# A change to a kernel

A Trainium2 kernel in Tile for eight cores. Each change is traced through the code before it is run; then its result is given, and at the end why.

## The inputs

From the reference program:

~~~python
kernel_name = 'mk_recurrent_d2_jaxref_r8_4d415b'
~~~

The reference program's inputs, by name, type and shape, before any split over the cores:

~~~text
L0_attn_x: bfloat16 [4, 512, 128]
L0_attn_global_token: bfloat16 [1, 1, 128]
L0_attn_qkv_w: bfloat16 [384, 128]
L0_attn_proj_w: bfloat16 [128, 128]
L0_attn_proj_b: bfloat16 [128]
L0_ffn_router_weight: bfloat16 [8, 128]
L0_ffn_router_bias: bfloat16 [8]
L0_ffn_gate_up_proj: bfloat16 [8, 128, 512]
L0_ffn_gate_up_bias: bfloat16 [8, 512]
L0_ffn_down_proj: bfloat16 [8, 256, 128]
L0_ffn_down_bias: bfloat16 [8, 128]
L1_attn_w_qkv: bfloat16 [3072, 128]
L1_attn_w_out: bfloat16 [128, 1024]
L1_attn_rel_bias: bfloat16 [255, 16]
L1_ffn_router_W: bfloat16 [128, 15]
L1_ffn_router_b: bfloat16 [15]
L1_ffn_sW1: bfloat16 [128, 128]
L1_ffn_sb1: bfloat16 [128]
L1_ffn_sW2: bfloat16 [128, 128]
L1_ffn_sb2: bfloat16 [128]
L1_ffn_eW1: bfloat16 [15, 128, 128]
L1_ffn_eb1: bfloat16 [15, 128]
L1_ffn_eW2: bfloat16 [15, 128, 128]
L1_ffn_eb2: bfloat16 [15, 128]
~~~

## The kernel

This version passes the check below. Parts that the changes do not touch are left out, as marked.

~~~python
import numpy as np
import ml_dtypes
from concourse import bass, mybir
F32 = mybir.dt.float32
F16 = mybir.dt.float16
BF16 = mybir.dt.bfloat16
AF = mybir.ActivationFunctionType
ALU = mybir.AluOpType
AX = mybir.AxisListType
MASK = -30000.0
GROUPS = [list(range(8))]
SILU7 = float(7.0 * 1.702 / (1.0 + np.exp(-7.0 * 1.702)))
def input_shard_spec():
    return {"L0_attn_x": (("core_a", "core_b"), None, None)}
def _consts():
    c = {}
    c["i16"] = np.eye(128, dtype=np.float16)
    j = np.zeros((128, 128), np.float16)
    for r in range(64):
        j[r, 63 - r] = 1.0
        j[64 + r, 64 + 63 - r] = 1.0
    bm = np.zeros((128, 16), np.float16)
# ... lines 23 to 29 left out
    bmpad = np.zeros((128, 4, 16), np.float16)
# ... lines 31 to 41 left out
    ka, qb = kaq[:, :, 0:513], kaq[:, :, 513:770]
# ... lines 43 to 47 left out
        ka[par, 4, 0] = MASK
# ... lines 49 to 64 left out
def kernel(tc, ins, outs):
    nc = tc.nc
    out = outs[0]
    C = {k: nc.inline_tensor(v, name="kc_" + k) for k, v in _consts().items()}
    pid = nc.partition_id()
    par = pid % 2
    bat = pid // 2
    import contextlib
    ctx = contextlib.ExitStack()
    with ctx:
        W = ctx.enter_context(tc.tile_pool(name="w", bufs=1))
        A = ctx.enter_context(tc.tile_pool(name="a", bufs=1))
        T = ctx.enter_context(tc.tile_pool(name="t", bufs=3))
        PB = ctx.enter_context(tc.tile_pool(name="pb", bufs=3, space=bass.MemoryType.PSUM))
        PM = ctx.enter_context(tc.tile_pool(name="pm", bufs=2, space=bass.MemoryType.PSUM))
        def pbig(dt=F32):
            return PB.tile([128, 1024], dt, name="big", tag="big")
        def pmm(shape=(128, 512), dt=F32):
            return PM.tile(list(shape), dt, name="mm", tag="mm")
        def th(a):
            return a.tensor if hasattr(a, "tensor") else a
        mm = nc.tensor.matmul
        V = nc.vector
        mhalf = W.tile([128, 4], F32, name="mhalf")
        V.memset(mhalf[:], -0.5)
        ones16 = W.tile([128, 256], F16, name="ones16")
        V.memset(ones16[:], 1.0)
        dummy = W.tile([128, 1], F32, name="dummy")
        nc.scalar.activation(dummy[:], mhalf[:, 0:1], AF.Exp)
        warm = pbig()
        for _ in range(20):
            mm(warm[:, 0:256], lhsT=ones16[:, 0:128], rhs=ones16[:], start=True, stop=True)
        x = ins["L0_attn_x"]
        xn_t = A.tile([128, 4, 128], BF16, name="x_nat")
# ... lines 99 to 101 left out
        def load(name, shape, src, eng=nc.sync, dt=BF16):
            t = W.tile(shape, dt, name=name)
            eng.dma_start(out=t[:], in_=src)
            return t
# ... lines 106 to 108 left out
        ka = kaq[:, 0:513]
        qb = kaq[:, 513:770]
        gT = load("gT", [128, 1], ins["L0_attn_global_token"].rearrange("a b c -> c (a b)"), nc.scalar)
# ... lines 112 to 114 left out
        bm128 = pk[:, 0:16]
        bmpad = pk[:, 16:80].rearrange("p (g m) -> p g m", g=4)
        selm = pk[:, 80:592].rearrange("p (g m) -> p g m", g=4)
        j16 = pk[:, 592:720]
        sel = load("sel", [128, 64], C["sel"][bass.ds(par, 1), :, :].rearrange("a p u -> (a p) u"), nc.gpsimd)
        bv = load("bv", [16, 16, 32], C["bv"].rearrange("p (g m) -> p g m", g=16), nc.scalar, F16)
        pw0 = load("pw0", [128, 128], ins["L0_attn_proj_w"][:, :], nc.scalar)
        gup = W.tile([128, 8, 512], BF16, name="gup")
        gsrc = ins["L0_ffn_gate_up_proj"].rearrange("e h n -> h e n")
        nc.sync.dma_start(out=gup[:, 0:4, 256:512], in_=gsrc[:, 0:4, 256:512])
        gub = W.tile([128, 8, 256], BF16, name="gub")
        nc.gpsimd.memset(gub[:], 0.0)
        gbt = th(ins["L0_ffn_gate_up_bias"])
        nc.sync.dma_start(out=gub[0:1, :, :], in_=bass.AP(gbt, 0, [[4096, 1], [512, 8], [1, 256]]))
        gbu = load("gbu", [16, 128], bass.AP(gbt, 256, [[512, 8], [128, 2], [1, 128]]))
        nc.sync.dma_start(out=gup[:, 4:8, 256:512], in_=gsrc[:, 4:8, 256:512])
        rbias = load("rbias", [128, 2, 16], bass.AP(th(ins["L1_attn_rel_bias"]), 0, [[16, 128], [127 * 16, 2], [1, 16]]))
        nc.sync.dma_start(out=gup[:, 0:4, 0:256], in_=gsrc[:, 0:4, 0:256])
        nc.sync.dma_start(out=gup[:, 4:8, 0:256], in_=gsrc[:, 4:8, 0:256])
        dwn = W.tile([128, 8, 2, 128], BF16, name="dwn")
        dsrc = ins["L0_ffn_down_proj"].rearrange("e (i p) h -> p e i h", p=128)
        for q in range(2):
            nc.sync.dma_start(out=dwn[:, 4 * q : 4 * q + 4, :, :], in_=dsrc[:, 4 * q : 4 * q + 4, :, :])
        dwb = load("dwb", [8, 128], ins["L0_ffn_down_bias"][:, :])
        pb0 = load("pb0", [128, 128], bass.AP(th(ins["L0_attn_proj_b"]), 0, [[0, 128], [1, 128]]))
        w1s = ins["L1_attn_w_qkv"].rearrange("(d w h) c -> d w h c", w=3, h=16)
        w1 = load("w1qk", [64, 2, 16, 128], w1s[:, 0:2, :, :])
        w1v = load("w1v", [64, 16, 128], w1s[:, 2, :, :])
        wo1 = load("wo1", [128, 1024], ins["L1_attn_w_out"][:, :])
        ew1 = W.tile([128, 16, 128], BF16, name="ew1")
        nc.sync.dma_start(out=ew1[:, 0:15, :], in_=ins["L1_ffn_eW1"].rearrange("e d h -> d e h"))
        nc.sync.dma_start(out=ew1[:, 15, :], in_=ins["L1_ffn_sW1"][:, :])
        rw1 = load("rw1", [128, 15], ins["L1_ffn_router_W"][:, :])
        rb1 = load("rb1", [128, 15], bass.AP(th(ins["L1_ffn_router_b"]), 0, [[0, 128], [1, 15]]))
        eb1 = W.tile([16, 128], BF16, name="eb1")
        nc.sync.dma_start(out=eb1[0:15, :], in_=ins["L1_ffn_eb1"][:, :])
        nc.sync.dma_start(out=eb1[15:16, :], in_=ins["L1_ffn_sb1"].rearrange("(a h) -> a h", a=1))
        ew2 = W.tile([128, 16, 128], BF16, name="ew2")
        nc.sync.dma_start(out=ew2[:, 0:15, :], in_=ins["L1_ffn_eW2"].rearrange("e d h -> d e h"))
        nc.sync.dma_start(out=ew2[:, 15, :], in_=ins["L1_ffn_sW2"][:, :])
        eb2 = W.tile([16, 128], BF16, name="eb2")
        nc.sync.dma_start(out=eb2[0:15, :], in_=ins["L1_ffn_eb2"][:, :])
        nc.sync.dma_start(out=eb2[15:16, :], in_=ins["L1_ffn_sb2"].rearrange("(a h) -> a h", a=1))
        wpad = W.tile([128, 2, 16, 32], BF16, name="wpad")
        V.memset(wpad[:], 0.0)
        ibf = W.tile([128, 128], BF16, name="ibf")
        V.tensor_copy(ibf[:], i16[:])
        i32 = W.tile([128, 128], F32, name="i32")
        V.tensor_copy(i32[:], i16[:])
        def lnorm(src, k, dst, nm):
            st = T.tile([128, k, 6], F32, name=nm + "st")
            mv = T.tile([128, k, 2], F32, name=nm + "mv")
            ve = T.tile([128, k], F32, name=nm + "ve")
            rs = T.tile([128, k], F32, name=nm + "rs")
# ... lines 169 to 173 left out
            nb = T.tile([128, k], F32, name=nm + "nb")
            V.scalar_tensor_tensor(nb[:], mv[:, :, 0], -1.0, rs[:], ALU.mult, ALU.mult)
            for i in range(k):
                if i % 2 == 0:
                    V.tensor_scalar(dst[:, i, :], src[:, i, :], mv[:, i, 0:1], rs[:, i : i + 1], ALU.subtract, ALU.mult)
                else:
                    nc.scalar.activation(dst[:, i, :], src[:, i, :], AF.Identity, scale=rs[:, i : i + 1], bias=nb[:, i : i + 1])
            return pw.ins
        xn32 = A.tile([128, 4, 128], F32, name="xn32")
        pow0 = lnorm(xn_t, 4, xn32, "l0")
        wp = pmm((128, 1024), BF16)
        for w in range(3):
            nc.tensor.transpose(wp[:, 128 * w : 128 * w + 128], wqkv0[:, w, :], ibf[:])
        nc.tensor.transpose(wp[:, 384:392], rw0[:], ibf[0:8, 0:8])
        nc.tensor.transpose(wp[:, 392:408], gbu[:], ibf[0:16, 0:16])
        for _ in range(12):
            mm(warm[:, 0:256], lhsT=ones16[:, 0:128], rhs=ones16[:], start=True, stop=True)
        wvk = W.tile([128, 2, 128], BF16, name="wvk")
        nc.scalar.copy(wpad[:, :, :, 0:8], wp[:, 0:256].rearrange("p (w h d) -> p w h d", w=2, h=16))
        nc.scalar.copy(wvk[:].rearrange("p a b -> p (a b)"), wp[:, 128:384])
        rw0t = W.tile([128, 8], F32, name="rw0t")
        nc.scalar.copy(rw0t[:], wp[:, 384:392])
        ubias = W.tile([128, 16], F32, name="ubias")
        V.tensor_scalar(ubias[:], wp[:, 392:408], 1.0, None, ALU.add)
        xT = A.tile([128, 513], F16, name="xT")
        xo32 = A.tile([128, 256], F32, name="xo32")
        xo16 = A.tile([128, 257], F16, name="xo16")
        xtp = pmm()
        for i in range(4):
            nc.tensor.transpose(xtp[:, 128 * i : 128 * i + 128], xn32[:, i, :], i32[:])
        nc.scalar.copy(xT[:, 0:512], xtp[:])
        V.tensor_copy(xT[:, 512:513], gT[:])
        xown = xtp[:].rearrange("c (p h u) -> c p h u", p=4, h=2)[:, :, bass.ds(par, 1), :]
        V.tensor_copy(xo32[:].rearrange("c (p h u) -> c p h u", p=4, h=1), xown)
        V.tensor_copy(xo16[:, 0:256], xo32[:])
        V.tensor_copy(xo16[:, 256:257], xo32[:, 0:1])
        kgp = pmm((128, 1))
        mm(kgp[:], lhsT=wvk[:, 0, :], rhs=gT[:], start=True, stop=True)
        kgbd = T.tile([128, 16], F16, name="kgbd")
        V.tensor_scalar(kgbd[:], bm128, kgp[:, 0:1], None, ALU.mult)
        up_ = pmm((128, 16))
        mm(up_[:], lhsT=wqkv0[:, 0, :], rhs=kgbd[:], start=True, stop=True)
        u0 = T.tile([128, 16], F16, name="u0")
        V.tensor_copy(u0[:], up_[:])
        negm0 = A.tile([128, 257], F16, name="negm0")
        va = A.tile([128, 4, 16, 32], F16, name="va")
        vg = A.tile([128, 16, 32], F16, name="vg")
        pg = A.tile([128, 257], BF16, name="pg")
        ext = W.tile([16, 768], F16, name="ext")
        xm = A.tile([128, 512], F16, name="xm")
        v1 = A.tile([128, 4, 16, 65], F16, name="v1")
        cw1 = A.tile([128, 2, 16], F32, name="cw1")
        with tc.issue_after(pow0):
# ... lines 227 to 229 left out
            nc.gpsimd.memset(va[:, :, :, 8:9], 1.0)
            nc.gpsimd.memset(pg[:], 0.0)
            nc.gpsimd.memset(ext[:], 0.0)
            nc.gpsimd.memset(xm[96:128, :], 1.0)
            nc.gpsimd.memset(v1[:, :, :, 64:65], 1.0)
            nc.gpsimd.memset(cw1[:], 1.0)
        s0p = pmm((16, 257))
        mm(s0p[:], lhsT=u0[:], rhs=xo16[:], start=True, stop=True)
        V.tensor_scalar(negm0[0:16, :], s0p[:], -1.0, 0.0, ALU.mult, ALU.min)
        qT = A.tile([128, 4, 257], F16, name="qT")
        kT = A.tile([128, 4, 513], F16, name="kT")
        def qk(g):
            kp = pbig()
            wk = wpad[:, 1, 4 * g : 4 * g + 4, :].rearrange("p a b -> p (a b)")
            wq = wpad[:, 0, 4 * g : 4 * g + 4, :].rearrange("p a b -> p (a b)")
            mm(kp[:, 0:512], lhsT=wk, rhs=xT[:, 0:512], start=True, stop=True)
            mm(kp[:, 512:513], lhsT=wk, rhs=xT[:, 512:513], start=True, stop=True)
            V.tensor_tensor(kT[:, g, :], kp[:, 0:513], ka, ALU.add)
            qp = pmm((128, 257))
            mm(qp[:], lhsT=wq, rhs=xo16[:], start=True, stop=False)
            mm(qp[:], lhsT=selm[:, g, :], rhs=negm0[:], start=False, stop=True)
            V.tensor_tensor(qT[:, g, :], qp[:], qb, ALU.add)
        def vproj():
            vp = pmm()
            for i in range(4):
                mm(vp[:, 128 * i : 128 * i + 128], lhsT=xT[:, 128 * i : 128 * i + 128], rhs=wvk[:, 1, :], start=True, stop=True)
            V.tensor_copy(va[:, :, :, 0:8], vp[:].rearrange("p (k h d) -> p k h d", k=4, h=16))
            gb = T.tile([128, 16], BF16, name="gb")
            V.tensor_copy(gb[:], gT[:].to_broadcast([128, 16]))
            vgp = pmm((16, 128))
            mm(vgp[:], lhsT=gb[:], rhs=wvk[:, 1, :], start=True, stop=True)
            V.tensor_copy(vg[0:16, :, :], bv[:])
            V.tensor_tensor(vg[0:16, :, 0:8], vgp[:].rearrange("p (h d) -> p h d", h=16), bv[:, :, 0:8], ALU.mult)
        SC = float(8 ** -0.5)
        lg_ = A.tile([128, 4, 16], F16, name="lg_")
        koff = [0, 256, 449, 578]
        kq0 = [1, 64, 128, 192]
        kw = [256, 193, 129, 65]
        def scores(g):
            pt = T.tile([128, 4, 643], BF16, name="PT", bufs=3)
            for rnd in range(2):
                sps = [pbig(), pbig()]
                wid = 449 if rnd == 0 else 194
                for kt in (2 * rnd, 2 * rnd + 1):
                    for j in range(4):
                        o = 512 * (j % 2) + koff[kt] - koff[2 * rnd]
                        mm(
                            sps[j // 2][:, o : o + kw[kt]],
                            lhsT=kT[32 * j : 32 * j + 32, g, 128 * kt : 128 * kt + 128],
                            rhs=qT[32 * j : 32 * j + 32, g, kq0[kt] : 257],
                            start=True,
                            stop=True,
                            tile_position=(32 * j, 0),
                        )
                for b in range(2):
                    nc.scalar.activation(
                        pt[:, 2 * b : 2 * b + 2, koff[2 * rnd] : koff[2 * rnd] + wid],
                        sps[b][:].rearrange("p (j c) -> p j c", j=2)[:, :, 0:wid],
                        AF.Exp,
                        scale=SC,
                    )
            return pt
        osb0 = A.tile([128, 4, 257], F32, name="osb0")
        def pv0(g, pt):
            ot = pmm((128, 257))
            mm(ot[:, 1:257], lhsT=vg[:, 4 * g : 4 * g + 4, :].rearrange("p a b -> p (a b)"), rhs=pg[:, 1:257], start=True, stop=False, skip_group_check=True)
            for kt in range(4):
                for j in range(4):
                    mm(
                        ot[32 * j : 32 * j + 32, kq0[kt] : 257],
                        lhsT=va[:, kt, 4 * g + j, :],
                        rhs=pt[:, j, koff[kt] : koff[kt] + kw[kt]],
                        start=False,
                        stop=(kt == 3),
                        skip_group_check=True,
                        tile_position=(0, 32 * j),
                    )
            V.tensor_copy(osb0[:, g, 1:257], ot[:, 1:257])
        def router(lg_ps, rb, E, k, dst, nm):
            lg = T.tile([128, 2, E], F32, name=nm + "lg")
            V.tensor_tensor(lg[:], lg_ps, rb.unsqueeze(1).to_broadcast([128, 2, E]), ALU.add)
            t8 = T.tile([128, 2, 8], F32, name=nm + "t8")
            ng = T.tile([128, 2], F32, name=nm + "ng")
            ex = T.tile([128, 2, E], F32, name=nm + "ex")
            sm = T.tile([128, 2], F32, name=nm + "sm")
# ... lines 315 to 319 left out
            rc = T.tile([128, 2], F32, name=nm + "rc")
# ... lines 321 to 324 left out
        uall = A.tile([128, 8, 512], F16, name="uall")
        acts = A.tile([128, 8, 512], F16, name="acts")
        def ffn_up(e):
            up = pmm()
            for i in range(2):
                mm(up[:, 256 * i : 256 * i + 256], lhsT=gup[:, e, 256 + 128 * i : 384 + 128 * i], rhs=xo16[:, 0:256], start=True, stop=True)
            for i in range(2):
                V.tensor_scalar(
                    uall[:, e, 256 * i : 256 * i + 256], up[:, 256 * i : 256 * i + 256], ubias[:, 2 * e + i : 2 * e + i + 1], 8.0, ALU.add, ALU.min
                )
            V.tensor_scalar(uall[:, e, :], uall[:, e, :], -6.0, None, ALU.max)
        def lgk(g):
            V.tensor_tensor(lg_[:, g, :], bmpad[:, g, :], kT[:, g, 512:513].to_broadcast([128, 16]), ALU.mult)
        qk(0)
        lg0 = pmm((128, 2, 8))
        for i in range(2):
            mm(lg0[:, i, :], lhsT=xo32[:, 128 * i : 128 * i + 128], rhs=rw0t[:], start=True, stop=True)
        cw0 = A.tile([128, 2, 8], F32, name="cw0")
        router(lg0[:], rb0[:], 8, 2, cw0, "r0")
        qk(1)
        pts = [scores(0)]
        cwt_ps = pmm((16, 256))
        for i in range(2):
            nc.tensor.transpose(cwt_ps[0:8, 128 * i : 128 * i + 128], cw0[:, i, :], i32[:])
        cwT0 = A.tile([8, 256], F16, name="cwT0")
        V.tensor_copy(cwT0[:], cwt_ps[0:8, :])
        cwd0 = nc.dram_tensor("cwd0", [8, 256], F16)
        nc.gpsimd.dma_start(out=cwd0[:, :], in_=cwT0[:])
        cwb0 = A.tile([128, 8, 256], F16, name="cwb0")
        nc.gpsimd.dma_start(out=cwb0[:], in_=bass.AP(cwd0[:, :].tensor, 0, [[0, 128], [256, 8], [1, 256]]))
        qk(2)
        pts.append(scores(1))
        qk(3)
        def ffn_ucw(e):
            uv = uall[:, e, :].rearrange("p (i n) -> p i n", i=2)
            eng = nc.gpsimd if e < 5 else V
            eng.tensor_tensor(uv, uv, cwb0[:, e : e + 1, :].to_broadcast([128, 2, 256]), ALU.mult)
        rbp = pmm((16, 256), BF16)
        nc.tensor.transpose(rbp[:, 0:128], rbias[:, 0, :], ibf[:])
        nc.tensor.transpose(rbp[:, 128:256], rbias[:, 1, :], ibf[:])
        rbl = W.tile([16, 1], F32, name="rbl")
        V.tensor_copy(rbl[:], rbp[:, 255:256])
        V.tensor_scalar(ext[:, 1:128], rbp[:, 0:127], rbl[:, 0:1], None, ALU.subtract)
        V.tensor_scalar(ext[:, 128:256], rbp[:, 128:256], rbl[:, 0:1], None, ALU.subtract)
        extd = nc.dram_tensor("extd", [16, 768], F16)
        nc.sync.dma_start(out=extd[:, :], in_=ext[:])
        bT = W.tile([128, 16, 256], F16, name="bT")
        et = extd[:, :].tensor
        nc.sync.dma_start(out=bT[0:64, :, :], in_=bass.AP(et, 1 + 192 - 64 * par, [[1, 64], [768, 16], [1, 256]]))
        nc.sync.dma_start(out=bT[64:128, :, :], in_=bass.AP(et, 1 + 64 - 64 * par, [[1, 64], [768, 16], [1, 256]]))
        nc.gpsimd.memset(bT[:, :, 0:1], 0.0)
        c0b = W.tile([16, 256], F16, name="c0b")
        V.tensor_copy(c0b[:], ext[:, bass.ds(448 * par, 256)])
        V.memset(c0b[:, 0:1], 0.0)
        c0tp = pmm((128, 2, 16), F16)
        for k in range(2):
            nc.tensor.transpose(c0tp[:, k, :], c0b[:, 128 * k : 128 * k + 128], i16[0:16, 0:16])
        c0T = W.tile([128, 2, 16], F16, name="c0T")
        V.tensor_copy(c0T[:], c0tp[:])
        gbp = pmm((128, 16), BF16)
        nc.tensor.transpose(gbp[:], eb1[:], ibf[0:16, 0:16])
        ebias = W.tile([128, 16], F32, name="ebias")
        V.tensor_copy(ebias[:], gbp[:])
        pwt = pmm((128, 128), BF16)
        nc.tensor.transpose(pwt[:], pw0[:], ibf[:])
        pwT = W.tile([128, 128], BF16, name="pwT")
        V.tensor_copy(pwT[:], pwt[:])
        xop = pmm((128, 2, 128))
        for p in range(4):
            mm(xop[64 * (p % 2) : 64 * (p % 2) + 64, p // 2, :], lhsT=sel[:], rhs=xn_t[:, p, :], start=True, stop=True)
        xo = A.tile([128, 2, 128], F32, name="xo")
        V.tensor_copy(xo[:], xop[:])
        for g in range(4):
            lgk(g)
        vproj()
        sgp = pmm((16, 257))
        for g in range(4):
            mm(sgp[:], lhsT=lg_[:, g, :], rhs=qT[:, g, :], start=(g == 0), stop=(g == 3))
        nc.scalar.activation(pg[0:16, 1:257], sgp[:, 1:257], AF.Exp, scale=SC)
        pts.append(scores(2))
        ffn_up(0)
        ffn_up(1)
        pv0(0, pts[0])
        ffn_up(2)
        pts.append(scores(3))
        for e in range(3):
            ffn_ucw(e)
        pv0(1, pts[1])
        ffn_up(3)
        ffn_up(4)
        w1k = W.tile([64, 16, 128], F16, name="w1k")
        nc.gpsimd.tensor_tensor(w1k[:], w1[:, 1, :, :], w1[:, 1, :, 127:128].to_broadcast([64, 16, 128]), ALU.subtract)
        ffn_ucw(3)
        ffn_ucw(4)
        wvp = pmm((128, 1024), BF16)
        for h in range(16):
            nc.tensor.transpose(wvp[:, 64 * h : 64 * h + 64], w1v[:, h, :], ibf[0:64, 0:64])
        wvT = W.tile([128, 1024], BF16, name="wvT")
        V.tensor_copy(wvT[:], wvp[:])
        wop = pmm((128, 1024), BF16)
        for k in range(8):
            nc.tensor.transpose(wop[:, 128 * k : 128 * k + 128], wo1[:, 128 * k : 128 * k + 128], ibf[:])
        woT = W.tile([128, 1024], BF16, name="woT")
        V.tensor_copy(woT[:], wop[:])
        pv0(2, pts[2])
        for e in range(5, 8):
            ffn_up(e)
        pv0(3, pts[3])
        for e in range(5, 8):
            ffn_ucw(e)
        def gate(e):
            gp = pbig()
            for ee in range(2):
                for i in range(2):
                    go = gp[:, 512 * ee + 256 * i : 512 * ee + 256 * i + 256]
                    mm(go, lhsT=gup[:, e + ee, 128 * i : 128 * i + 128], rhs=xo16[:, 0:256], start=True, stop=False)
                    mm(go, lhsT=gub[:, e + ee, 128 * i : 128 * i + 128], rhs=ones16[:, 0:256], start=False, stop=True)
            z = T.tile([128, 1024], F16, name="z", bufs=2)
            nc.scalar.activation(z[:], gp[:], AF.Silu, scale=1.702)
            V.tensor_scalar(z[:], z[:], SILU7, 1.0 / 1.702, ALU.min, ALU.mult)
            V.tensor_tensor(
                acts[:, e : e + 2, :].rearrange("p a b -> p (a b)"), z[:], uall[:, e : e + 2, :].rearrange("p a b -> p (a b)"), ALU.mult
            )
        def down(e):
            for i in range(2):
                for ee in range(2):
                    for k in range(2):
                        mm(
                            facc[:, 512 * i : 512 * i + 128],
                            lhsT=acts[:, e + ee, 256 * k + 128 * i : 256 * k + 128 * i + 128],
                            rhs=dwn[:, e + ee, k, :],
                            start=False,
                            stop=(e + ee == 7 and k == 1),
                            skip_group_check=True,
                        )
        gate(0)
        gate(2)
        facc = pbig()
        for i in range(2):
            mm(facc[:, 512 * i : 512 * i + 128], lhsT=cwT0[:, 128 * i : 128 * i + 128], rhs=dwb[:], start=True, stop=False, skip_group_check=True)
        down(0)
        gate(4)
        down(2)
        gate(6)
        down(4)
        down(6)
        mh = W.tile([128, 16, 128], F16, name="mh")
        for q in range(2):
            mp = pbig()
            for k in range(8):
                h = 8 * q + k
                mm(mp[:, 128 * k : 128 * k + 128], lhsT=w1[:, 0, h, :], rhs=w1k[:, h, :], start=True, stop=True)
            nc.scalar.activation(mh[:, 8 * q : 8 * q + 8, :].rearrange("p a b -> p (a b)"), mp[:], AF.Copy, scale=0.125)
        g0 = A.tile([128, 2, 128], F32, name="g0")
        nc.scalar.activation(g0[:], facc[:].rearrange("p (a b) -> p a b", a=2)[:, :, 0:128], AF.Silu)
        nc.scalar.activation(dummy[:], g0[:, 0, 0:1], AF.Exp, scale=0.0)
        V.tensor_copy(osb0[:, :, 0:1], osb0[:, :, 256:257])
        o0 = A.tile([128, 2, 128], F16, name="o0")
        for t in range(2):
            tp = pmm((128, 4, 128))
            for g in range(4):
                nc.tensor.transpose(tp[:, g, :], osb0[:, g, 128 * t : 128 * t + 128], i32[:])
            tv = tp[:].rearrange("p g (j e) -> p (g j) e", j=4)
            rc0 = T.tile([128, 16, 1], F32, name="rc0")
# ... lines 489 to 493 left out
        o0T = A.tile([128, 256], F16, name="o0T")
# ... lines 495 to 499 left out
        x1 = A.tile([128, 2, 128], F32, name="x1")
        V.tensor_tensor(x1[:], sp0[:], g0[:], ALU.mult)
        V.tensor_tensor(x1[:], x1[:], xo[:], ALU.add)
        xn1 = A.tile([128, 2, 128], F16, name="xn1")
        lnorm(x1, 2, xn1, "l1")
        x1tp = pmm((128, 256), F16)
        for t in range(2):
            nc.tensor.transpose(x1tp[:, 128 * t : 128 * t + 128], xn1[:, t, :], i16[:])
        x1T = A.tile([128, 256], F16, name="x1T")
        V.tensor_copy(x1T[:], x1tp[:])
        ev1 = A.tile([128, 8, 256], F16, name="ev1")
        with tc.collective(replica_groups=GROUPS, shared_outs=[ev1[:]], sems=1) as cc:
            (recv,) = cc.sems
            cc.remote_dma_broadcast_einops(ev1[:], x1T[:], remote_sem=recv, repeat="R p f -> S p R f")
            cc.wait_inc(recv, 16, acquire=[ev1[:]])
        xf = A.tile([128, 512], F16, name="xf")
        def spread():
            for dst, n in ((xm, 127), (xf, 128)):
                for h in range(2):
                    V.tensor_copy(
                        dst[0:n, :].rearrange("c (p h u) -> c h p u", p=4, h=2)[:, h : h + 1, :, :],
                        ev1[0:n, bass.ds(2 * bat + h, 1), :].rearrange("c h (p u) -> c h p u", p=4),
                    )
        G = []
        def gproj(q):
            gt = A.tile([128, 4, 256], F16, name=f"G{q}")
            gp = pbig()
            for k in range(4):
                mm(gp[:, 256 * k : 256 * k + 256], lhsT=mh[:, 4 * q + k, :], rhs=x1T[:], start=True, stop=True)
            if q % 2 == 0:
                nc.scalar.copy(gt[:].rearrange("p a b -> p (a b)"), gp[:])
            else:
                V.tensor_copy(gt[:].rearrange("p a b -> p (a b)"), gp[:])
            G.append(gt)
        hs = uall[:].rearrange("p e (a b) -> p (e a) b", a=2)
        def ffn1_up(e):
            hp = pbig()
            for k in range(4):
                mm(hp[:, 256 * k : 256 * k + 256], lhsT=ew1[:, e + k, :], rhs=x1T[:], start=True, stop=True)
            for k in range(4):
                nc.scalar.activation(hs[:, e + k, :], hp[:, 256 * k : 256 * k + 256], AF.Relu, bias=ebias[:, e + k : e + k + 1])
        def ffn1_cw(e):
            n = min(4, 15 - e)
            nc.gpsimd.tensor_tensor(hs[:, e : e + n, :], hs[:, e : e + n, :], cwb1[:, e : e + n, :], ALU.mult)
        g1 = A.tile([128, 2, 128], F32, name="g1")
        def ffn1_down():
            fa = pmm((128, 2, 128))
            for i in range(2):
                mm(fa[:, i, :], lhsT=cwT1[:, 128 * i : 128 * i + 128], rhs=eb2[:], start=True, stop=False)
                for e in range(16):
                    mm(fa[:, i, :], lhsT=hs[:, e, 128 * i : 128 * i + 128], rhs=ew2[:, e, :], start=False, stop=(e == 15))
            tnh = T.tile([128, 2, 128], F32, name="tnh", bufs=1)
            nc.scalar.activation(tnh[:], fa[:], AF.Tanh, scale=0.5)
            V.scalar_tensor_tensor(g1[:], tnh[:], 1.0, fa[:], ALU.add, ALU.mult)
        def vproj1(kt):
            vp = pbig()
            for k in range(2):
                mm(vp[:, 512 * k : 512 * k + 512], lhsT=xf[:, 128 * kt : 128 * kt + 128], rhs=wvT[:, 512 * k : 512 * k + 512], start=True, stop=True)
            nc.scalar.copy(v1[:, kt, :, 0:64], vp[:].rearrange("p (h d) -> p h d", h=16))
        nms = {}
        def pass1(c, t):
            if t == 0:
                nms[c] = T.tile([128, 2, 2], F16, name="nm")
            nm = nms[c]
            sp = pbig()
            for k in range(2):
                h = 2 * c + k
                so = sp[:, 512 * k : 512 * k + 512]
                mm(so, lhsT=G[h // 4][:, h % 4, 128 * t : 128 * t + 128], rhs=xm[:], start=True, stop=True)
                if t == 1:
                    mm(so[:, 0:256], lhsT=j16, rhs=bT[:, h, :], start=False, stop=True, skip_group_check=True)
            V.tensor_reduce(nm[:, t, :], sp[:].rearrange("p (k c) -> p k c", k=2), AX.X, ALU.max, negate=True)
        def maxima(c):
            nm = nms[c]
            V.tensor_copy(nm[0:1, 0, :], c0m[:, 2 * c : 2 * c + 2])
            nmp = pmm((2, 256), F16)
            for t in range(2):
                nc.tensor.transpose(nmp[:, 128 * t : 128 * t + 128], nm[:, t, :], i16[:])
            nmT = T.tile([2, 256], F16, name="nmT")
            V.tensor_copy(nmT[:], nmp[:])
            nc.sync.dma_start(out=G[c // 2][127:128, 2 * (c % 2) : 2 * (c % 2) + 2, :], in_=nmT[:])
        def c0max():
            cp = pmm((16, 512))
            gc = T.tile([128, 16], F16, name="gc", bufs=1)
            for q in range(4):
                V.tensor_copy(gc[:, 4 * q : 4 * q + 4], G[q][:, :, 0])
            mm(cp[:], lhsT=gc[:], rhs=xm[:], start=True, stop=True)
            mm(cp[:, 0:256], lhsT=i16[0:16, 0:16], rhs=c0b[:], start=False, stop=True, skip_group_check=True)
            cm = T.tile([16, 1], F16, name="cm", bufs=1)
            V.tensor_reduce(cm[:], cp[:], AX.X, ALU.max, negate=True)
            ct = pmm((1, 16), F16)
            nc.tensor.transpose(ct[:], cm[:], i16[0:16, 0:16])
            V.tensor_copy(c0m[:], ct[:])
        c0m = W.tile([1, 16], F16, name="c0m")
        ptl = {}
        def pass2(c, k):
# ... lines 596 to 604 left out
            pt = T.tile([128, 4, 256], F16, name="pt", bufs=4)
            nc.scalar.activation(pt[:].rearrange("p a b -> p (a b)"), sp[:], AF.Exp)
            ptl[h] = pt
        oT = A.tile([128, 8, 256], F16, name="oT")
        def pv1(c):
# ... lines 610 to 615 left out
            rc = T.tile([128, 4, 1], F32, name="rc1")
            opv = ops[:].rearrange("p t k d -> p (t k) d")
            V.reciprocal(rc[:], opv[:, :, 64:65])
            osb = T.tile([128, 4, 64], F16, name="osb")
# ... lines 620 to 641 left out
        cwT1 = A.tile([16, 256], F16, name="cwT1")
        nc.scalar.copy(cwT1[:], cwt1_ps[:])
        cwd1 = nc.dram_tensor("cwd1", [16, 256], F16)
        nc.sync.dma_start(out=cwd1[:, :], in_=cwT1[:])
        cwb1 = A.tile([128, 15, 256], F16, name="cwb1")
# ... lines 647 to 673 left out
        ob = A.tile([128, 2, 128], BF16, name="ob")
        for t in range(2):
            xo2 = T.tile([128, 128], F32, name="xo2", bufs=2)
            V.scalar_tensor_tensor(xo2[:], s1p[:, t, :], 0.5, g1[:, t, :], ALU.mult, ALU.mult)
            V.tensor_tensor(ob[:, t, :], xo2[:], x1[:, t, :], ALU.add)
        ev2 = [A.tile([128, 8, 128], BF16, name=f"ev2{t}") for t in range(2)]
# ... lines 680 to 685 left out
        BS = 512 * 128
# ... lines 687 to 700 left out
~~~

## The check

Each version is built for the chip and then run in the instruction-level simulator with its race detector on. The run must end, and the outputs must be finite and agree with the reference within bounds. A version can fail by a data race, a semaphore race, a deadlock, NaN or inf, wrong values, a read of memory that it has not written, or a refusal by the build. The simulator fills memory that was never written with NaN and refuses most reads of bytes that still belong to an earlier tile. Tile gives a tile its slot at its first write; tiles of one tag take their slots in the order in which the code first writes them, while other ready work may be reordered; a deadlock over slots is found when the kernel is built.

## Change 1, to the kernel above

~~~diff
--- before.py
+++ after.py
@@ -75,12 +75,14 @@
         W = ctx.enter_context(tc.tile_pool(name="w", bufs=1))
         A = ctx.enter_context(tc.tile_pool(name="a", bufs=1))
         T = ctx.enter_context(tc.tile_pool(name="t", bufs=3))
-        PB = ctx.enter_context(tc.tile_pool(name="pb", bufs=3, space=bass.MemoryType.PSUM))
-        PM = ctx.enter_context(tc.tile_pool(name="pm", bufs=2, space=bass.MemoryType.PSUM))
+        c0x = contextlib.ExitStack()
+        PB0 = c0x.enter_context(tc.tile_pool(name="pb0", bufs=2, space=bass.MemoryType.PSUM))
+        PM0 = c0x.enter_context(tc.tile_pool(name="pm0", bufs=4, space=bass.MemoryType.PSUM))
+        psum = [PB0, PM0]
         def pbig(dt=F32):
-            return PB.tile([128, 1024], dt, name="big", tag="big")
+            return psum[0].tile([128, 1024], dt, name="big", tag="big")
         def pmm(shape=(128, 512), dt=F32):
-            return PM.tile(list(shape), dt, name="mm", tag="mm")
+            return psum[1].tile(list(shape), dt, name="mm", tag="mm")
         def th(a):
             return a.tensor if hasattr(a, "tensor") else a
         mm = nc.tensor.matmul
@@ -122,12 +124,12 @@
         gup = W.tile([128, 8, 512], BF16, name="gup")
         gsrc = ins["L0_ffn_gate_up_proj"].rearrange("e h n -> h e n")
         nc.sync.dma_start(out=gup[:, 0:4, 256:512], in_=gsrc[:, 0:4, 256:512])
+        gbt = th(ins["L0_ffn_gate_up_bias"])
+        gbu = load("gbu", [16, 128], bass.AP(gbt, 256, [[512, 8], [128, 2], [1, 128]]))
+        nc.sync.dma_start(out=gup[:, 4:8, 256:512], in_=gsrc[:, 4:8, 256:512])
         gub = W.tile([128, 8, 256], BF16, name="gub")
         nc.gpsimd.memset(gub[:], 0.0)
-        gbt = th(ins["L0_ffn_gate_up_bias"])
         nc.sync.dma_start(out=gub[0:1, :, :], in_=bass.AP(gbt, 0, [[4096, 1], [512, 8], [1, 256]]))
-        gbu = load("gbu", [16, 128], bass.AP(gbt, 256, [[512, 8], [128, 2], [1, 128]]))
-        nc.sync.dma_start(out=gup[:, 4:8, 256:512], in_=gsrc[:, 4:8, 256:512])
         rbias = load("rbias", [128, 2, 16], bass.AP(th(ins["L1_attn_rel_bias"]), 0, [[16, 128], [127 * 16, 2], [1, 16]]))
         nc.sync.dma_start(out=gup[:, 0:4, 0:256], in_=gsrc[:, 0:4, 0:256])
         nc.sync.dma_start(out=gup[:, 4:8, 0:256], in_=gsrc[:, 4:8, 0:256])
@@ -141,20 +143,6 @@
         w1 = load("w1qk", [64, 2, 16, 128], w1s[:, 0:2, :, :])
         w1v = load("w1v", [64, 16, 128], w1s[:, 2, :, :])
         wo1 = load("wo1", [128, 1024], ins["L1_attn_w_out"][:, :])
-        ew1 = W.tile([128, 16, 128], BF16, name="ew1")
-        nc.sync.dma_start(out=ew1[:, 0:15, :], in_=ins["L1_ffn_eW1"].rearrange("e d h -> d e h"))
-        nc.sync.dma_start(out=ew1[:, 15, :], in_=ins["L1_ffn_sW1"][:, :])
-        rw1 = load("rw1", [128, 15], ins["L1_ffn_router_W"][:, :])
-        rb1 = load("rb1", [128, 15], bass.AP(th(ins["L1_ffn_router_b"]), 0, [[0, 128], [1, 15]]))
-        eb1 = W.tile([16, 128], BF16, name="eb1")
-        nc.sync.dma_start(out=eb1[0:15, :], in_=ins["L1_ffn_eb1"][:, :])
-        nc.sync.dma_start(out=eb1[15:16, :], in_=ins["L1_ffn_sb1"].rearrange("(a h) -> a h", a=1))
-        ew2 = W.tile([128, 16, 128], BF16, name="ew2")
-        nc.sync.dma_start(out=ew2[:, 0:15, :], in_=ins["L1_ffn_eW2"].rearrange("e d h -> d e h"))
-        nc.sync.dma_start(out=ew2[:, 15, :], in_=ins["L1_ffn_sW2"][:, :])
-        eb2 = W.tile([16, 128], BF16, name="eb2")
-        nc.sync.dma_start(out=eb2[0:15, :], in_=ins["L1_ffn_eb2"][:, :])
-        nc.sync.dma_start(out=eb2[15:16, :], in_=ins["L1_ffn_sb2"].rearrange("(a h) -> a h", a=1))
         wpad = W.tile([128, 2, 16, 32], BF16, name="wpad")
         V.memset(wpad[:], 0.0)
         ibf = W.tile([128, 128], BF16, name="ibf")
@@ -185,7 +173,6 @@
         for w in range(3):
             nc.tensor.transpose(wp[:, 128 * w : 128 * w + 128], wqkv0[:, w, :], ibf[:])
         nc.tensor.transpose(wp[:, 384:392], rw0[:], ibf[0:8, 0:8])
-        nc.tensor.transpose(wp[:, 392:408], gbu[:], ibf[0:16, 0:16])
         for _ in range(12):
             mm(warm[:, 0:256], lhsT=ones16[:, 0:128], rhs=ones16[:], start=True, stop=True)
         wvk = W.tile([128, 2, 128], BF16, name="wvk")
@@ -193,16 +180,13 @@
         nc.scalar.copy(wvk[:].rearrange("p a b -> p (a b)"), wp[:, 128:384])
         rw0t = W.tile([128, 8], F32, name="rw0t")
         nc.scalar.copy(rw0t[:], wp[:, 384:392])
-        ubias = W.tile([128, 16], F32, name="ubias")
-        V.tensor_scalar(ubias[:], wp[:, 392:408], 1.0, None, ALU.add)
-        xT = A.tile([128, 513], F16, name="xT")
+        xT = A.tile([128, 512], F16, name="xT")
         xo32 = A.tile([128, 256], F32, name="xo32")
         xo16 = A.tile([128, 257], F16, name="xo16")
         xtp = pmm()
         for i in range(4):
             nc.tensor.transpose(xtp[:, 128 * i : 128 * i + 128], xn32[:, i, :], i32[:])
-        nc.scalar.copy(xT[:, 0:512], xtp[:])
-        V.tensor_copy(xT[:, 512:513], gT[:])
+        nc.scalar.copy(xT[:], xtp[:])
         xown = xtp[:].rearrange("c (p h u) -> c p h u", p=4, h=2)[:, :, bass.ds(par, 1), :]
         V.tensor_copy(xo32[:].rearrange("c (p h u) -> c p h u", p=4, h=1), xown)
         V.tensor_copy(xo16[:, 0:256], xo32[:])
@@ -237,18 +221,27 @@
         mm(s0p[:], lhsT=u0[:], rhs=xo16[:], start=True, stop=True)
         V.tensor_scalar(negm0[0:16, :], s0p[:], -1.0, 0.0, ALU.mult, ALU.min)
         qT = A.tile([128, 4, 257], F16, name="qT")
-        kT = A.tile([128, 4, 513], F16, name="kT")
+        kT = A.tile([128, 4, 512], F16, name="kT")
+        def wk(g):
+            return wpad[:, 1, 4 * g : 4 * g + 4, :].rearrange("p a b -> p (a b)")
+        def wq(g):
+            return wpad[:, 0, 4 * g : 4 * g + 4, :].rearrange("p a b -> p (a b)")
         def qk(g):
-            kp = pbig()
-            wk = wpad[:, 1, 4 * g : 4 * g + 4, :].rearrange("p a b -> p (a b)")
-            wq = wpad[:, 0, 4 * g : 4 * g + 4, :].rearrange("p a b -> p (a b)")
-            mm(kp[:, 0:512], lhsT=wk, rhs=xT[:, 0:512], start=True, stop=True)
-            mm(kp[:, 512:513], lhsT=wk, rhs=xT[:, 512:513], start=True, stop=True)
-            V.tensor_tensor(kT[:, g, :], kp[:, 0:513], ka, ALU.add)
+            kp = pmm()
+            mm(kp[:], lhsT=wk(g), rhs=xT[:], start=True, stop=True)
+            V.tensor_tensor(kT[:, g, :], kp[:], ka[:, 0:512], ALU.add)
             qp = pmm((128, 257))
-            mm(qp[:], lhsT=wq, rhs=xo16[:], start=True, stop=False)
+            mm(qp[:], lhsT=wq(g), rhs=xo16[:], start=True, stop=False)
             mm(qp[:], lhsT=selm[:, g, :], rhs=negm0[:], start=False, stop=True)
             V.tensor_tensor(qT[:, g, :], qp[:], qb, ALU.add)
+        lg_ = A.tile([128, 4, 16], F16, name="lg_")
+        def kglobal():
+            kc = pmm((128, 4, 1))
+            for g in range(4):
+                mm(kc[:, g, :], lhsT=wk(g), rhs=gT[:], start=True, stop=True)
+            kgs = T.tile([128, 4, 1], F16, name="kgs")
+            V.tensor_tensor(kgs[:], kc[:], ka[:, 512:513].unsqueeze(1).to_broadcast([128, 4, 1]), ALU.add)
+            V.tensor_tensor(lg_[:], bmpad, kgs[:].to_broadcast([128, 4, 16]), ALU.mult)
         def vproj():
             vp = pmm()
             for i in range(4):
@@ -261,30 +254,29 @@
             V.tensor_copy(vg[0:16, :, :], bv[:])
             V.tensor_tensor(vg[0:16, :, 0:8], vgp[:].rearrange("p (h d) -> p h d", h=16), bv[:, :, 0:8], ALU.mult)
         SC = float(8 ** -0.5)
-        lg_ = A.tile([128, 4, 16], F16, name="lg_")
         koff = [0, 256, 449, 578]
         kq0 = [1, 64, 128, 192]
         kw = [256, 193, 129, 65]
         def scores(g):
             pt = T.tile([128, 4, 643], BF16, name="PT", bufs=3)
             for rnd in range(2):
-                sps = [pbig(), pbig()]
                 wid = 449 if rnd == 0 else 194
-                for kt in (2 * rnd, 2 * rnd + 1):
-                    for j in range(4):
-                        o = 512 * (j % 2) + koff[kt] - koff[2 * rnd]
-                        mm(
-                            sps[j // 2][:, o : o + kw[kt]],
-                            lhsT=kT[32 * j : 32 * j + 32, g, 128 * kt : 128 * kt + 128],
-                            rhs=qT[32 * j : 32 * j + 32, g, kq0[kt] : 257],
-                            start=True,
-                            stop=True,
-                            tile_position=(32 * j, 0),
-                        )
                 for b in range(2):
+                    sp = pbig()
+                    for kt in (2 * rnd, 2 * rnd + 1):
+                        for j in (2 * b, 2 * b + 1):
+                            o = 512 * (j % 2) + koff[kt] - koff[2 * rnd]
+                            mm(
+                                sp[:, o : o + kw[kt]],
+                                lhsT=kT[32 * j : 32 * j + 32, g, 128 * kt : 128 * kt + 128],
+                                rhs=qT[32 * j : 32 * j + 32, g, kq0[kt] : 257],
+                                start=True,
+                                stop=True,
+                                tile_position=(32 * j, 0),
+                            )
                     nc.scalar.activation(
                         pt[:, 2 * b : 2 * b + 2, koff[2 * rnd] : koff[2 * rnd] + wid],
-                        sps[b][:].rearrange("p (j c) -> p j c", j=2)[:, :, 0:wid],
+                        sp[:].rearrange("p (j c) -> p j c", j=2)[:, :, 0:wid],
                         AF.Exp,
                         scale=SC,
                     )
@@ -333,8 +325,10 @@
                     uall[:, e, 256 * i : 256 * i + 256], up[:, 256 * i : 256 * i + 256], ubias[:, 2 * e + i : 2 * e + i + 1], 8.0, ALU.add, ALU.min
                 )
             V.tensor_scalar(uall[:, e, :], uall[:, e, :], -6.0, None, ALU.max)
-        def lgk(g):
-            V.tensor_tensor(lg_[:, g, :], bmpad[:, g, :], kT[:, g, 512:513].to_broadcast([128, 16]), ALU.mult)
+        def ffn_ucw(e):
+            uv = uall[:, e, :].rearrange("p (i n) -> p i n", i=2)
+            eng = nc.gpsimd if e < 6 else V
+            eng.tensor_tensor(uv, uv, cwb0[:, e : e + 1, :].to_broadcast([128, 2, 256]), ALU.mult)
         qk(0)
         lg0 = pmm((128, 2, 8))
         for i in range(2):
@@ -349,16 +343,44 @@
         cwT0 = A.tile([8, 256], F16, name="cwT0")
         V.tensor_copy(cwT0[:], cwt_ps[0:8, :])
         cwd0 = nc.dram_tensor("cwd0", [8, 256], F16)
-        nc.gpsimd.dma_start(out=cwd0[:, :], in_=cwT0[:])
+        nc.sync.dma_start(out=cwd0[:, :], in_=cwT0[:])
         cwb0 = A.tile([128, 8, 256], F16, name="cwb0")
-        nc.gpsimd.dma_start(out=cwb0[:], in_=bass.AP(cwd0[:, :].tensor, 0, [[0, 128], [256, 8], [1, 256]]))
+        cwd = nc.sync.dma_start(out=cwb0[:], in_=bass.AP(cwd0[:, :].tensor, 0, [[0, 128], [256, 8], [1, 256]]))
+        with tc.issue_after(cwd.ins):
+            ew1 = W.tile([128, 16, 128], BF16, name="ew1")
+            nc.sync.dma_start(out=ew1[:, 0:15, :], in_=ins["L1_ffn_eW1"].rearrange("e d h -> d e h"))
+            nc.sync.dma_start(out=ew1[:, 15, :], in_=ins["L1_ffn_sW1"][:, :])
+            rw1 = load("rw1", [128, 15], ins["L1_ffn_router_W"][:, :])
+            rb1 = load("rb1", [128, 15], bass.AP(th(ins["L1_ffn_router_b"]), 0, [[0, 128], [1, 15]]))
+            eb1 = W.tile([16, 128], BF16, name="eb1")
+            nc.sync.dma_start(out=eb1[0:15, :], in_=ins["L1_ffn_eb1"][:, :])
+            nc.sync.dma_start(out=eb1[15:16, :], in_=ins["L1_ffn_sb1"].rearrange("(a h) -> a h", a=1))
+            ew2 = W.tile([128, 16, 128], BF16, name="ew2")
+            nc.sync.dma_start(out=ew2[:, 0:15, :], in_=ins["L1_ffn_eW2"].rearrange("e d h -> d e h"))
+            nc.sync.dma_start(out=ew2[:, 15, :], in_=ins["L1_ffn_sW2"][:, :])
+            eb2 = W.tile([16, 128], BF16, name="eb2")
+            nc.sync.dma_start(out=eb2[0:15, :], in_=ins["L1_ffn_eb2"][:, :])
+            nc.sync.dma_start(out=eb2[15:16, :], in_=ins["L1_ffn_sb2"].rearrange("(a h) -> a h", a=1))
+        gbp = pmm((128, 32), BF16)
+        nc.tensor.transpose(gbp[:, 0:16], gbu[:], ibf[0:16, 0:16])
+        ubias = W.tile([128, 16], F32, name="ubias")
+        V.tensor_scalar(ubias[:], gbp[:, 0:16], 1.0, None, ALU.add)
         qk(2)
         pts.append(scores(1))
+        kglobal()
         qk(3)
-        def ffn_ucw(e):
-            uv = uall[:, e, :].rearrange("p (i n) -> p i n", i=2)
-            eng = nc.gpsimd if e < 5 else V
-            eng.tensor_tensor(uv, uv, cwb0[:, e : e + 1, :].to_broadcast([128, 2, 256]), ALU.mult)
+        vproj()
+        sgp = pmm((16, 257))
+        for g in range(4):
+            mm(sgp[:], lhsT=lg_[:, g, :], rhs=qT[:, g, :], start=(g == 0), stop=(g == 3))
+        nc.scalar.activation(pg[0:16, 1:257], sgp[:, 1:257], AF.Exp, scale=SC)
+        pts.append(scores(2))
+        ffn_up(0)
+        ffn_up(1)
+        pv0(0, pts[0])
+        pts.append(scores(3))
+        ffn_up(2)
+        pv0(1, pts[1])
         rbp = pmm((16, 256), BF16)
         nc.tensor.transpose(rbp[:, 0:128], rbias[:, 0, :], ibf[:])
         nc.tensor.transpose(rbp[:, 128:256], rbias[:, 1, :], ibf[:])
@@ -381,10 +403,19 @@
             nc.tensor.transpose(c0tp[:, k, :], c0b[:, 128 * k : 128 * k + 128], i16[0:16, 0:16])
         c0T = W.tile([128, 2, 16], F16, name="c0T")
         V.tensor_copy(c0T[:], c0tp[:])
-        gbp = pmm((128, 16), BF16)
-        nc.tensor.transpose(gbp[:], eb1[:], ibf[0:16, 0:16])
-        ebias = W.tile([128, 16], F32, name="ebias")
-        V.tensor_copy(ebias[:], gbp[:])
+        w1k = W.tile([64, 16, 128], F16, name="w1k")
+        nc.gpsimd.tensor_tensor(w1k[:], w1[:, 1, :, :], w1[:, 1, :, 127:128].to_broadcast([64, 16, 128]), ALU.subtract)
+        ffn_up(3)
+        for e in range(4):
+            ffn_ucw(e)
+        ffn_up(4)
+        pv0(2, pts[2])
+        ffn_up(5)
+        pv0(3, pts[3])
+        ffn_up(6)
+        ffn_up(7)
+        for e in range(4, 8):
+            ffn_ucw(e)
         pwt = pmm((128, 128), BF16)
         nc.tensor.transpose(pwt[:], pw0[:], ibf[:])
         pwT = W.tile([128, 128], BF16, name="pwT")
@@ -394,44 +425,6 @@
             mm(xop[64 * (p % 2) : 64 * (p % 2) + 64, p // 2, :], lhsT=sel[:], rhs=xn_t[:, p, :], start=True, stop=True)
         xo = A.tile([128, 2, 128], F32, name="xo")
         V.tensor_copy(xo[:], xop[:])
-        for g in range(4):
-            lgk(g)
-        vproj()
-        sgp = pmm((16, 257))
-        for g in range(4):
-            mm(sgp[:], lhsT=lg_[:, g, :], rhs=qT[:, g, :], start=(g == 0), stop=(g == 3))
-        nc.scalar.activation(pg[0:16, 1:257], sgp[:, 1:257], AF.Exp, scale=SC)
-        pts.append(scores(2))
-        ffn_up(0)
-        ffn_up(1)
-        pv0(0, pts[0])
-        ffn_up(2)
-        pts.append(scores(3))
-        for e in range(3):
-            ffn_ucw(e)
-        pv0(1, pts[1])
-        ffn_up(3)
-        ffn_up(4)
-        w1k = W.tile([64, 16, 128], F16, name="w1k")
-        nc.gpsimd.tensor_tensor(w1k[:], w1[:, 1, :, :], w1[:, 1, :, 127:128].to_broadcast([64, 16, 128]), ALU.subtract)
-        ffn_ucw(3)
-        ffn_ucw(4)
-        wvp = pmm((128, 1024), BF16)
-        for h in range(16):
-            nc.tensor.transpose(wvp[:, 64 * h : 64 * h + 64], w1v[:, h, :], ibf[0:64, 0:64])
-        wvT = W.tile([128, 1024], BF16, name="wvT")
-        V.tensor_copy(wvT[:], wvp[:])
-        wop = pmm((128, 1024), BF16)
-        for k in range(8):
-            nc.tensor.transpose(wop[:, 128 * k : 128 * k + 128], wo1[:, 128 * k : 128 * k + 128], ibf[:])
-        woT = W.tile([128, 1024], BF16, name="woT")
-        V.tensor_copy(woT[:], wop[:])
-        pv0(2, pts[2])
-        for e in range(5, 8):
-            ffn_up(e)
-        pv0(3, pts[3])
-        for e in range(5, 8):
-            ffn_ucw(e)
         def gate(e):
             gp = pbig()
             for ee in range(2):
@@ -450,7 +443,7 @@
                 for ee in range(2):
                     for k in range(2):
                         mm(
-                            facc[:, 512 * i : 512 * i + 128],
+                            facc[i][:],
                             lhsT=acts[:, e + ee, 256 * k + 128 * i : 256 * k + 128 * i + 128],
                             rhs=dwn[:, e + ee, k, :],
                             start=False,
@@ -459,15 +452,25 @@
                         )
         gate(0)
         gate(2)
-        facc = pbig()
+        facc = [pmm((128, 128)) for _ in range(2)]
         for i in range(2):
-            mm(facc[:, 512 * i : 512 * i + 128], lhsT=cwT0[:, 128 * i : 128 * i + 128], rhs=dwb[:], start=True, stop=False, skip_group_check=True)
+            mm(facc[i][:], lhsT=cwT0[:, 128 * i : 128 * i + 128], rhs=dwb[:], start=True, stop=False, skip_group_check=True)
         down(0)
         gate(4)
         down(2)
         gate(6)
         down(4)
         down(6)
+        wvp = pmm((128, 1024), BF16)
+        for h in range(16):
+            nc.tensor.transpose(wvp[:, 64 * h : 64 * h + 64], w1v[:, h, :], ibf[0:64, 0:64])
+        wvT = W.tile([128, 1024], BF16, name="wvT")
+        V.tensor_copy(wvT[:], wvp[:])
+        wop = pmm((128, 1024), BF16)
+        for k in range(8):
+            nc.tensor.transpose(wop[:, 128 * k : 128 * k + 128], wo1[:, 128 * k : 128 * k + 128], ibf[:])
+        woT = W.tile([128, 1024], BF16, name="woT")
+        V.tensor_copy(woT[:], wop[:])
         mh = W.tile([128, 16, 128], F16, name="mh")
         for q in range(2):
             mp = pbig()
@@ -476,7 +479,8 @@
                 mm(mp[:, 128 * k : 128 * k + 128], lhsT=w1[:, 0, h, :], rhs=w1k[:, h, :], start=True, stop=True)
             nc.scalar.activation(mh[:, 8 * q : 8 * q + 8, :].rearrange("p a b -> p (a b)"), mp[:], AF.Copy, scale=0.125)
         g0 = A.tile([128, 2, 128], F32, name="g0")
-        nc.scalar.activation(g0[:], facc[:].rearrange("p (a b) -> p a b", a=2)[:, :, 0:128], AF.Silu)
+        for i in range(2):
+            nc.scalar.activation(g0[:, i, :], facc[i][:], AF.Silu)
         nc.scalar.activation(dummy[:], g0[:, 0, 0:1], AF.Exp, scale=0.0)
         V.tensor_copy(osb0[:, :, 0:1], osb0[:, :, 256:257])
         o0 = A.tile([128, 2, 128], F16, name="o0")
@@ -507,6 +511,9 @@
             nc.tensor.transpose(x1tp[:, 128 * t : 128 * t + 128], xn1[:, t, :], i16[:])
         x1T = A.tile([128, 256], F16, name="x1T")
         V.tensor_copy(x1T[:], x1tp[:])
+        c0x.close()
+        psum[0] = ctx.enter_context(tc.tile_pool(name="pb", bufs=3, space=bass.MemoryType.PSUM))
+        psum[1] = ctx.enter_context(tc.tile_pool(name="pm", bufs=2, space=bass.MemoryType.PSUM))
         ev1 = A.tile([128, 8, 256], F16, name="ev1")
         with tc.collective(replica_groups=GROUPS, shared_outs=[ev1[:]], sems=1) as cc:
             (recv,) = cc.sems
@@ -520,6 +527,10 @@
                         dst[0:n, :].rearrange("c (p h u) -> c h p u", p=4, h=2)[:, h : h + 1, :, :],
                         ev1[0:n, bass.ds(2 * bat + h, 1), :].rearrange("c h (p u) -> c h p u", p=4),
                     )
+        gbp = pmm((128, 16), BF16)
+        nc.tensor.transpose(gbp[:], eb1[:], ibf[0:16, 0:16])
+        ebias = W.tile([128, 16], F32, name="ebias")
+        V.tensor_copy(ebias[:], gbp[:])
         G = []
         def gproj(q):
             gt = A.tile([128, 4, 256], F16, name=f"G{q}")
~~~

### Trace

1. The diff in order.
 - PSUM pools become `pb0` (2 bufs) and `pm0` (4 bufs) on `c0x`, chosen through the list `psum`.
 - The `gub` memset and load move behind `gbu` and the second `gup` load.
 - The L1 FFN loads leave the head.
 - The `gbu` transpose and `ubias` leave `wp`.
 - `xT` and `kT` lose column 512; `qk` uses `pmm` for `kp`.
 - `kglobal` replaces `lgk`.
 - `scores` holds one `pbig` at a time.
 - `ffn_ucw` moves up, with gpsimd for e < 6.
 - `cwd0`/`cwb0` DMAs go to sync; the L1 loads follow under `tc.issue_after(cwd.ins)`.
 - `ubias` gets its own `gbp`.
 - Attention, ffn_up, rbias and transpose blocks are reordered.
 - `facc` becomes two `pmm` tiles.
 - `wvT` and `woT` move after `down(6)`.
 - After `x1T`, `c0x.close()` and pools `pb` (3), `pm` (2).
 - `ebias` moves after that.

2. PSUM space. A `big` tile is 1024 x 4 = 4096 bytes, two banks. First phase: 2 x 2 + 4 x 1 = 8 banks. Second phase: 3 x 2 + 2 x 1 = 8. The Trainium skill (PSUM) gives 8 banks of 2 KiB per partition. Each phase fits exactly, provided the first is released. `pmm((128,1024), BF16)` is 2048 bytes, one bank.

3. Does any old PSUM tile survive `c0x.close()`? `facc` is last read by the two Silu activations into `g0`. `sp0` is read in `x1`. `x1tp` is read by `V.tensor_copy(x1T[:], x1tp[:])`, directly before the close. `warm` ends with the 12 matmuls, and `xtp` with `xown`. All printed later users call `pbig()`/`pmm()`, which look up `psum` at call time. The exit stack closes `pm0` before `pb0`, the reverse of opening, and no other pool was opened after them. The new tiles' first writes are traced after every old accessor, so Tile's release dependencies cover the reused banks.

4. Head loads. `gbt` is now defined before `gbu` uses it. `gub` is memset by gpsimd, then row 0 is written by sync; the two overlap in partition 0 of one tile, so Tile orders them. Reader `gate` comes far later.

5. Is `wp[:, 392:408]` still read anywhere? Its only reader was `ubias`, which now reads `gbp[:, 0:16]`. The transpose of `gbu` [16,128] BF16 gives [128,16] BF16 in PSUM: 16 elements, even and contiguous, start 0. Columns 16:32 are never written and never read. `ubias` is written before `ffn_up(0)` in the trace.

6. Who still reads column 512? `xT[:, 512:513]` was read only in `qk`; `kT[:, g, 512:513]` only in `lgk`. Both readers are gone. `vproj` reads `xT` up to 512. In `scores`, kt = 3 takes keys 384:512, inside `kT`. `qk` adds `ka[:, 0:512]` to a 512-wide `kp`: shapes agree, with one PSUM input.

7. `kglobal`. For g = 0..3, `mm(kc[:, g, :], lhsT=wk(g), rhs=gT[:])` contracts 128 partitions, BF16 on both sides, and writes one fp32 column. Each `start=True` clears the bank's bits; does that harm earlier columns? The Trainium skill (PSUM) says only bits are cleared, not data, and no group here is open across the clear. `kgs` = `kc` + `ka[:, 512:513]` viewed [128,1,1], broadcast to [128,4,1]: same value as old column 512, rounded to F16 as `kT` was. `lg_` = `bmpad` [128,4,16] times `kgs` broadcast, which is the four old `lgk` calls in one. `wpad` comes from `wp`, already copied. `lg_` precedes `sgp`.

8. `scores`, PSUM rows. The four row positions are 32j. For b = 0, j = 0 writes bank 0 of `sp` and j = 1 bank 1, since o = 512*(j%2)+...; b = 1 gets j = 2, 3 on another tile. Round 0: columns 0:256 and 256:449. Round 1: 0:129 and 129:194. All lie below 512, and each bank sees one row tile only, so the row-tile collision on one bank is absent. The activation reads 0:449 or 0:194, all written.

9. `PT` slots: three. First writes run scores 0, 1, 2, then 3. Does 3 wait for something traced later? Slot 0 is freed by `pv0(0, pts[0])`, traced before `scores(3)`. That `pv0` needs `vg`, `va` (`vproj`) and `pg` (after `sgp`), which precede it. The `sgp` inputs need `qk(3)`, also earlier. No cycle.

10. Moved DMAs. `cwT0` to `cwd0`, then `cwb0`, both F16 with no cast, so HWDGE is legal. The Trainium skill (DMA) states that one queue does not order a read after a write; a completion wait is needed. Tile must supply it through the DRAM tensor. The same form, `bass.AP(<tensor>, ...)` over a `dram_tensor` written on sync, is `extd`/`bT`, so the tracking is by that tensor, and the change of queue does not remove it.

11. `issue_after(cwd.ins)`: could a load queued behind `cwd` be needed by it? `cwd` needs `cwT0`, from `cw0`, from `router(lg0, rb0)`; none uses `ew1`, `rw1`, `eb1`, `ew2` or `eb2`. All loads there use sync, `cwd`'s engine. `eb1` is first read by the new `ebias` transpose after the close. `rw1` and `rb1` are consumed in layer 1. `ebias` precedes its `ffn1_up` readers. The interior of router is partly left out and unchanged.

12. `ffn_ucw`: gpsimd for 0..5, SBUF operands only. Called 0..3 after ffn_up 0..3, then 4..7 after ffn_up 7. Each `uall[:, e]` is complete first, and `gate` follows.

13. `facc` in four-slot `pm0`. Both tiles get their first write with `start=True` over 128 columns, each in its own bank; 16 accumulating matmuls per i follow with `start=False`. Between them only `gate` allocates, and from `pb0`. Then `wvp` and `wop` take the other two slots, each freed by a copy. The next tiles (`tp`) can take those. `mp` needs `pb0` slots, freed by `gate`'s Silu. No wait is circular. `g0[:, i, :]` from `facc[i]` covers all 256 columns.

14. Reordered block: `ext` is memset before `rbp` is used; `w1k` is before `mh`; `wvT` and `woT` have readers only in layer 1; `xo` is before `x1`. SBUF growth is three tiny `kgs` slots (pool `T`, bufs=3) against slightly shrunken `xT` and `kT`; no sum is made here.

15. Weighing: no step left a fault. The riskiest new access is the first write of the new `pb`/`pm` tiles over banks of `pb0`/`pm0`; it is closed by `c0x.close()` standing after `V.tensor_copy(x1T[:], x1tp[:])`, the last printed access of an old tile, with release dependencies behind it. Second is the `cwd0` round trip on sync, closed by the tracked DRAM tensor. The forecast is that the version passes.

Verdict before the run: it passes the check (chance of passing: 83 in 100).

### Result

The version passed the check.

## Why change 1 passed

A near version read memory that it had not written, or went out of bounds:

~~~text
concourse.bass_interp.WorkerFailure: Worker process crashed during simulation: 1 (exit code 1), 2 (exit code 1), 3 (exit code 1), 4 (exit code 1), 5 (exit code 1), 6 (exit code 1), 7 (exit code 1), 8 (exit code 1)
Worker 1 raised RuntimeError: Attempt to read data for sbuf tensor uall_285 (id: 58) accessed memory that's uninitialized
(The other workers' errors are in this exception's `raised`, and on stderr.)
~~~

From that version to this one:

~~~diff
--- before.py
+++ after.py
@@ -406,7 +406,7 @@
         w1k = W.tile([64, 16, 128], F16, name="w1k")
         nc.gpsimd.tensor_tensor(w1k[:], w1[:, 1, :, :], w1[:, 1, :, 127:128].to_broadcast([64, 16, 128]), ALU.subtract)
+        ffn_up(3)
         for e in range(4):
             ffn_ucw(e)
-        ffn_up(3)
         ffn_up(4)
         pv0(2, pts[2])
~~~

The place most easily broken is `uall`. `ffn_ucw(e)` rewrites it in place, `eng.tensor_tensor(uv, uv, cwb0[...], ALU.mult)`, so slice e must already hold what `ffn_up(e)` stores there; nothing else printed fills `uall` before.

Here `ffn_up(0)`, `ffn_up(1)` and `ffn_up(2)` stand earlier, and `ffn_up(3)` comes directly before `for e in range(4): ffn_ucw(e)`. Every slice 0 to 3 is written in full first: two 256-column `V.tensor_scalar` stores, then the clamp at -6.0. Slices 4 to 7 follow the same rule: `ffn_up(4)` to `ffn_up(7)` precede the second loop.

In the near version the loop stood one line above `ffn_up(3)`, so its last trip, e = 3, read a slice with no writer yet. Worker 1's message agrees: `uall_285` was read uninitialized. All eight workers crashed; the errors of the other seven are not printed. The message names no instruction and no slice, but the reader is `ffn_ucw(3)` on gpsimd, the only read that the two differing lines reorder against its writer.

The deciding rule comes from the message and the dependency tracking: Tile orders a read after writes traced before it, and a write traced later cannot supply it. The original kernel was protected by `ffn_up(3)` standing before its separate `ffn_ucw(3)`.

On a chip. No chip run of this version is shown, and a pass in the simulator leaves that open.

The trace in hindsight. The forecast was right. Step 12 decided it: it takes calls 0..3 after ffn_up 0..3 and 4..7 after ffn_up 7, which is the order the near version broke.

Step 13 holds where it says "Between them only `gate` allocates": `down` is called between too, but it allocates nothing; its "16 accumulating matmuls per i" recounts to 4 calls x 2 x 2 = 16. 

Step 10 guessed that Tile tracks the `cwd0` tensor, and step 3 that release dependencies cover the reused banks; the pass settles both for the simulator only. Parts of `lnorm` and `router` stayed unseen.

To carry over. When calls are regrouped into a loop that updates a buffer in place, check for every trip, the last above all, that the call which first fills that slice is traced before the loop.
